# A change to a kernel

A Trainium2 kernel in raw Bass. Each change is traced through the code before it is run; then its result is given, and at the end why.

## The inputs

From the reference program:

~~~python
kernel_name = 'mk_adj_preln_d4_adj_r2_f748b3'
~~~

The reference program's inputs, by name, type and shape:

~~~text
x: float32 [8, 1024, 128]
adj: float32 [8, 1024, 1024]
L0_gnn_fc_w: float32 [128, 1024]
L0_gnn_fc_b: float32 [1024]
L0_gnn_q_w: float32 [128, 1]
L0_gnn_q_b: float32 [1]
L0_gnn_k_w: float32 [128, 1]
L0_gnn_k_b: float32 [1]
L0_gnn_fp_w: float32 [1024, 128]
L0_gnn_fp_b: float32 [128]
L1_gnn_W: float32 [128, 128]
L1_gnn_a: float32 [4, 64]
L2_gnn_epsilon: float32 []
L2_gnn_W1: float32 [128, 512]
L2_gnn_b1: float32 [512]
L2_gnn_rms_weight: float32 [512]
L2_gnn_W2: float32 [512, 128]
L2_gnn_b2: float32 [128]
L3_gnn_W1: float32 [5, 128, 256]
L3_gnn_b1: float32 [5, 256]
L3_gnn_W2: float32 [5, 256, 128]
L3_gnn_b2: float32 [5, 128]
L3_gnn_fusion_w: float32 [5]
~~~

## The kernel

This version passes the check below. Parts that the changes do not touch are left out, as marked.

~~~python
from contextlib import ExitStack
import numpy as np
import concourse.bass as bass
from concourse import mybir
F32 = mybir.dt.float32
BF16 = mybir.dt.bfloat16
ALU = mybir.AluOpType
ACT = mybir.ActivationFunctionType
AX = mybir.AxisListType
B, N, D = 8, 1024, 128
P = 128
NT = N // P
HALF = N // 2
HT = NT // 2
H0, H1 = 8, 4
HD1 = D // H1
# ... lines 17 to 28 left out
UNITS0, UNITS1 = 2 * H0, 2 * H1
QROW, GROW, DROW = 0, 32, 64
ROWS = 96
# ... lines 32 to 35 left out
REST_PE = [(5, "hT1", 0), (6, "rows1", 0), (7, "hW1", 0), (8, "cols1", 0), (8.5, "mean1", 0),
           (11.75, "below1", 0), (100, "below1", 1), (101, "below1", 2),
           (18.5, "hT2", 0), (19.5, "agg2", 0)] + \
          [(a + 4, "tileC", t) for t, a in enumerate(TILE)] + [(a + 3, "tileB", t) for t, a in enumerate(TILE)] + \
          [(a, "tileA", t) for t, a in enumerate(TILE)]
REST_DVE = [(3.5, "final", 0), (3.5, "stats1", 0), (5, "shift1", 0), (7.5, "rows1", 0), (8, "bar1", 0),
            (9.5, "cols1", 0), (9.5, "hW1", 0), (9.5, "mean1", 0), (11.5, "rest1", 0), (11.5, "low1", 0),
            (17.5, "x2", 0), (17.5, "stats2", 0), (18, "shift2", 0), (21.5, "agg2", 0)] + \
# ... lines 44 to 50 stand in the diff
            [(a + 2, "tile_rstd", t) for t, a in enumerate(TILE_AT)]
REST_SP = [(8, "r1", 0), (8, "rb1", 0), (9, "rb1", 1), (12, "rb1", 2), (12, "rb1", 3), (31, "store", 0)]
ADJ_PE = (20.5, 21.5, 22, 22.5, 23.5, 25.5, 27.5, 29)
PREP_PE = [(10.5, "hT0", 0), (104, "rows0", 0), (14.5, "cols0", 0), (15.5, "mean0", 0)] + \
          [(a, "adj", t) for t, a in enumerate(ADJ_PE)]
PREP_DVE = [(8, "stats0", 0), (9, "shift0", 0), (13, "bar0", 0), (14, "rows0", 0), (16, "cols0", 0), (17, "mean0", 0)]
PREP_ACT = [(9, "norm0", 0), (12, "hT0", 0), (14, "rows0", 0)] + \
           [(a, "adj_cast", t) for t, a in enumerate((20.5, 20.5, 21.5, 22, 22.8, 23.8, 24.8, 26.95))] + \
           [(a, "adj_T", t) for t, a in enumerate((21.4, 22.4, 23.1, 23.6, 24.9, 26.9, 28.9, 30))]
PREP_POOL = [(8, "rstd0", 0), (28, "residual", 0)]
PREP_SP = [(5, "x", 0), (14, "r0", 0)] + [(a, "adj", t) for t, a in enumerate((13, 13, 20, 21, 22, 23, 24, 25))]
HEADS_PE = [(4 * (h - 1) + 2 * g, "values", (h, g)) for h in range(1, H0) for g in range(2)]
NEXT_PE = [(28, "values", (0, 0)), (29.5, "values", (0, 1))]
HEADS_ACT = [(4 * (h - 1) + 2 * g + 1, "values", (h, g)) for h in range(1, H0) for g in range(2)]
NEXT_ACT = [(29, "values", (0, 0)), (31, "values", (0, 1))]
# ... lines 66 to 68 left out
def unit_list(with0, with1):
    out = []
    for k in range(UNITS0):
        out += [(0, k)] * with0
# ... lines 73 to 76 left out
class Reuse:
    def __init__(self, *names):
        self.last, self.age = dict.fromkeys(names), dict.fromkeys(names, 0)
    def read_by(self, name, semaphore, per, k, ahead):
        self.last[name], self.age[name] = (semaphore, per, k, ahead), 0
# ... lines 82 to 89 left out
class Iteration:
    def __init__(self, b, parity=None, with0=True, with1=True, prep=True):
        self.parity = b % 2 if parity is None else parity
        self.b, self.with0, self.with1, self.prep = b, with0, with1, prep
        self.first = not with1
        self.setup = isinstance(b, int) and b < 0
        self.units = unit_list(with0, with1)
        self.u0 = 0 if self.first else (b - 1) * len(FULL) + UNITS0
        self.outputs, turn = {}, 0
        for pos in range(POSITIONS):
            if with0:
                self.outputs[0, pos] = turn % 3
                turn += 1
            if pos % 2:
                for _, k in self.after(pos // 2):
                    for part in range(2):
                        self.outputs[1, 2 * k + part] = turn % 3
                        turn += 1
            turn += self.first and pos == 27
    def after(self, k):
        return [(1, i) for i in L1_AFTER.get(k, ())] if self.with1 else []
    def unit(self, layer, k):
        at = self.units.index((layer, k))
        return at % 2, self.u0 + at
    def bank(self, kind, i):
        return self.outputs[kind, i]
    def older(self, at):
        before = [] if self.first else [(0, UNITS0 - 2, 1), (0, UNITS0 - 1, 1)]
        seq = before + [(layer, k, 0) for layer, k in self.units]
        at -= 0 if before else 2
        return (seq[at] if at >= 0 else None), (seq[at + 1] if at + 1 >= 0 else None)
def plan(pos, it, rest, prep, heads=(), follow=(), width=1.0):
    out = []
    if it.with1:
        out += [(p, s, a, it.b - 1) for p, s, a in rest]
    if it.with0:
        out += [(p, s, a, it.b) for p, s, a in heads]
    if it.prep:
        out += [(p, s, a, it.b + 1) for p, s, a in list(prep) + list(follow)]
    return [piece[1:] for piece in sorted((x for x in out if pos <= x[0] < pos + width), key=lambda x: x[0])]
def build(nc, ins, out):
    with ExitStack() as ctx:
        def sb(name, shape, dt=F32):
            return ctx.enter_context(nc.sbuf_tensor(name, shape, dt))
        def pb(name, shape, dt=F32):
            return ctx.enter_context(nc.psum_tensor(name, shape, dt))
        def sem(name):
            return ctx.enter_context(nc.semaphore(name))
# ... lines 138 to 186 left out
        gd1 = sb("gd1", [P, NT, 3 * H1])
# ... lines 188 to 198 left out
        z1 = sb("z1", [P, NT, H1])
        rz1 = sb("rz1", [P, NT, H1])
# ... lines 201 to 207 left out
        h2s = shared[:, 10 * HID:10 * HID + 3 * NT * D // 2].bitcast(BF16).rearrange("p (k t d) -> p k t d", k=3, t=NT)
        V1 = HD1 + 1
        at = [0]
        def part_of_shared(size):
            at[0] += size
            assert at[0] <= 5 * 2 * HID + 3 * NT * D // 2
            return shared[:, at[0] - size:at[0]]
# ... lines 215 to 221 stand in the diff
        psTb = psT[:].bitcast(BF16)
        psS = pb("psS", [P, 2, 512])
        r_dram = (nc.dram_tensor("r0_rows", [B, H0, N], F32).ap(), nc.dram_tensor("r1_rows", [B, H1, N], F32).ap())
        x3_dram = nc.dram_tensor("x3_rows", [B, NODES3, D], F32).ap()
        w_loaded, w_cleared, a_loaded = sem("w_loaded"), sem("w_cleared"), sem("a_loaded")
        set_pe, set_act, set_dve, set_pool = sem("set_pe"), sem("set_act"), sem("set_dve"), sem("set_pool")
        x_loaded, x_kept = sem("x_loaded"), sem("x_kept")
        adj_loaded = [sem(f"adj_loaded{i}") for i in range(2)]
        cast_done, trans_done, adjT_done, empty_done = sem("cast_done"), sem("trans_done"), sem("adjT_done"), [sem(f"empty_done{i}") for i in range(2)]
        ln_v = [sem(f"ln_v{i}") for i in range(3)]
        ln_rstd = [sem(f"ln_rstd{i}") for i in range(3)]
        ln_done = [sem(f"ln_done{i}") for i in range(3)]
        hT_pe = [sem(f"hT_pe{i}") for i in range(3)]
        hT_done = [sem(f"hT_done{i}") for i in range(3)]
        rows_pe = [sem(f"rows_pe{i}") for i in range(2)]
        rows_max = [sem(f"rows_max{i}") for i in range(2)]
        rows_done = [sem(f"rows_done{i}") for i in range(2)]
        r_stored = [sem(f"r_stored{i}") for i in range(2)]
        rb_loaded = [[sem(f"rb{i}_loaded{j}") for j in range(2)] for i in range(2)]
        cols_pe = [sem(f"cols_pe{i}") for i in range(2)]
        cols_done = [sem(f"cols_done{i}") for i in range(2)]
        bar_done = [sem(f"bar_done{i}") for i in range(2)]
        mean_pe = [sem(f"mean_pe{i}") for i in range(2)]
        mean_done = [sem(f"mean_done{i}") for i in range(2)]
        residual = sem("residual")
        p_ready = sem("p_ready")
        values_pe, values_done, hW_pe, hW_done = sem("values_pe"), sem("values_done"), sem("hW_pe"), sem("hW_done")
        out_pe = [sem(f"out_pe{i}") for i in range(3)]
# ... lines 250 to 256 stand in the diff
        agg_pe, agg_done = sem("agg_pe"), sem("agg_done")
        tileA_pe, bias_done, square_done, sv_done, srstd_done = (sem(n) for n in ("tileA_pe", "bias_done", "square_done", "sv_done", "srstd_done"))
        norm_done, tanh_done, gate_done, tileB_pe, gateT_done, x3_done = (sem(n) for n in ("norm_done", "tanh_done", "gate_done", "tileB_pe", "gateT_done", "x3_done"))
        stored = sem("stored")
        passed = sem("passed")
        l3_clear, l3_in, l3_x, l3_v, l3_p, l3_a, l3_t, l3_out = (sem(n) for n in ("l3_clear", "l3_in", "l3_x", "l3_v", "l3_p", "l3_a", "l3_t", "l3_out"))
# ... lines 263 to 270 left out
        def over_batch(eng, body):
# ... lines 272 to 276 left out
            body(Iteration(B, with0=False, prep=False))
# ... lines 278 to 312 left out
        hW_bank = (psT[:], psO[:, 3])
# ... lines 314 to 317 left out
        BALL = ((psT, (0, 1, 2)), (psO[:, 3], (3, 4, 5)), (psT, (6, 7)))
# ... lines 319 to 321 left out
        def _(sp):
# ... lines 323 to 345 left out
            def r_store(layer):
                def go(_, g):
                    sp.wait_ge(rows_done[layer], g * 4 + 2)
                    sp.dma_start(at(r_dram[layer], g), rows[layer][QROW:QROW + (H0, H1)[layer], :]).then_inc(r_stored[layer], 16)
                return go
            def rb_load(layer, h, g, it):
# ... lines 352 to 356 left out
                elif layer == 0 and not it.setup:
# ... lines 358 to 366 left out
            stages = {"x": x_load, "adj": adj_load, "r0": r_store(0), "r1": r_store(1), "store": store}
# ... lines 368 to 374 left out
            for dst, src in weights:
                sp.dma_start(dst, src, allow_slow_non_contiguous=True).then_inc(w_loaded, 16)
# ... lines 377 to 391 left out
            sp.wait_ge(out_pe[1], 2 * UNITS1 * B)
            for dst, src in [(w31, ins["L3_gnn_W1"].rearrange("g p h -> p g h")),
# ... lines 394 to 397 left out
                sp.dma_start(dst, src).then_inc(l3_in, 16)
# ... lines 399 to 413 left out
        def _(pe):
            banks = Reuse("S0", "S1", "T", "G", "O0", "O1", "O2")
            def bank_free(name, b):
                if banks.last[name] is not None:
                    pe.wait_ge(*banks.free(name, b))
# ... lines 419 to 421 left out
            pe.transpose(psO[:, 2, 0:P], w_l1[:], ident[:]).then_inc(set_pe, 1)
# ... lines 423 to 430 left out
            pe.wait_ge(a_loaded, 16 * 2 * H1)
# ... lines 432 to 459 left out
            def score_cols(layer, heads, ahead):
                def go(_, g, it):
                    pe.wait_ge(rows_done[layer], 4 * (g + 1))
                    for half in range(2):
                        bank_free(f"S{half}", it.b)
                        for t in range(HT):
                            lo = P * (HT * half + t)
                            last = pe.transpose(psS[:, half, ROWS * t:ROWS * (t + 1)], rows[layer][:, lo:lo + P], ident[0:ROWS, 0:ROWS])
                        last.then_inc(cols_pe[layer], 1)
                        banks.read_by(f"S{half}", cols_done[layer], 2, half + 1, ahead)
                return go
            def mean(layer, weight, bank, ahead):
                def go(_, g, it):
                    pe.wait_ge(bar_done[layer], g + 1)
                    bank_free(bank, it.b)
                    pe.matmul(mean_bank[layer][:, 0:D], hbar[:], weight[:], start=True, stop=True).then_inc(mean_pe[layer], 1)
                    banks.read_by(bank, mean_done[layer], 1, 1, ahead)
                return go
            def values0(arg, g, it, ahead):
                h, group = arg
                pe.wait_ge(hT_done[0], 2 * (g + 1))
                bank_free("G", it.b)
                for t in range(HT):
                    lo = P * (HT * group + t)
                    last = pe.matmul(psG[:, P * t:P * (t + 1)], h0T[:, 1 - it.parity if h == 0 else it.parity, lo:lo + P], wc[:, h], start=True, stop=True)
                last.then_inc(values_pe, 1)
                banks.read_by("G", values_done, 2 * H0, 2 * h + group + 1, ahead)
            def hW1(_, c, it):
                pe.wait_ge(hT_done[1], 2 * (c + 1))
                bank_free("T", it.b)
                for half in range(2):
                    for t in range(HT):
                        lo = P * (HT * half + t)
                        last = pe.matmul(hW_bank[half][:, P * t:P * (t + 1)], hrT[:, lo:lo + P], w_l1[:], start=True, stop=True)
                    last.then_inc(hW_pe, 1)
                banks.read_by("T", hW_done, 3, 1, -1)
            def adj(t, p, it):
# ... lines 497 to 501 left out
                banks.read_by("T", adjT_done, NT, t + 1, 1)
            def agg2(_, c, it):
                pe.wait_ge(split_pool, 2 * (c + 1))
                pe.wait_ge(split_act, 2 * (c + 1))
                for half in range(2):
                    bank_free(f"S{half}", it.b)
                    for t in range(NT):
                        for part in range(3):
                            last = pe.matmul(psS[:, half], h2s[:, part, t], adjT[:, 1 - it.parity, t, HALF * half:HALF * (half + 1)],
                                             start=(t == 0 and part == 0), stop=(t == NT - 1 and part == 2))
                    last.then_inc(agg_pe, 1)
                    banks.read_by(f"S{half}", agg_done, 2, half + 1, -1)
            def tile_a(t, c, it):
                pe.wait_ge(agg_done, 2 * c + t // HT + 1)
                bank_free(f"S{t % 2}", it.b)
                pe.matmul(psS[:, t % 2], aggT[:, P * t:P * (t + 1)], w1[:], start=True, stop=True).then_inc(tileA_pe, 1)
                banks.read_by(f"S{t % 2}", bias_done, NT, t + 1, -1)
            def tile_b(t, c, it):
# ... lines 520 to 524 left out
                banks.read_by("T", gateT_done, NT, t + 1, -1)
            def tile_c(t, c, it):
# ... lines 527 to 529 left out
                for k in range(KC):
                    last = pe.matmul(psO[:, 3, 0:D], gateT[:, t % 2, k], w2[:, k], start=(k == 0), stop=(k == KC - 1))
                last.then_inc(out_pe[2], 1)
            stages = {"hT0": transposes(0, h0, 1), "hT1": transposes(1, hr, -1), "hT2": transposes(2, hr, -1),
                      "rows0": score_rows(0, 1), "rows1": score_rows(1, -1),
                      "cols0": score_cols(0, H0, 1), "cols1": score_cols(1, H1, -1),
                      "mean0": mean(0, wtot, "T", 1), "mean1": mean(1, w_l1, "S1", -1), "hW1": hW1, "adj": adj,
                      "agg2": agg2, "tileA": tile_a, "tileB": tile_b, "tileC": tile_c}
            def tasks(it, pos, width=0.5):
                for stage, arg, g in plan(pos, it, REST_PE, PREP_PE, HEADS_PE, NEXT_PE, width):
                    if stage == "values":
                        values0(arg, g, it, 1 if arg[0] == 0 else 0)
                    else:
                        stages[stage](arg, g, it)
            def unit0(it, pos):
                k, b = pos // 2, it.b
                buf, n = it.unit(0, k)
                bank = it.bank(0, pos)
# ... lines 548 to 550 left out
                bank_free(f"O{bank}", b)
                for i in range(2):
                    if i == 1:
                        tasks(it, pos + 0.5, 0.25)
                    lo = P * (2 * (pos % 2) + i)
                    for t in range(NT):
                        last = pe.matmul(psO[:, bank, (D + 1) * i:(D + 1) * (i + 1)], pT[:, buf, t, lo:lo + P],
                                         val0[:, (k // 2) % 2, t], start=(t == 0), stop=(t == NT - 1))
                last.then_inc(out_pe[0], 1)
                banks.read_by(f"O{bank}", scaled_done, 2 * UNITS0, pos + 1, 0)
            def unit1(it, k):
                buf, n = it.unit(1, k)
                pe.wait_ge(p_ready, n + 1)
                pe.wait_ge(ab_dve, 2 * it.b)
                for i in range(HT):
                    bank = it.bank(1, 2 * k + i // 2)
                    if i % 2 == 0:
                        bank_free(f"O{bank}", it.b)
                    for t in range(NT):
                        last = pe.matmul(psO[:, bank, 6 * V1 * (i % 2):6 * V1 * (i % 2 + 1)], pT_mask[:, buf, t, P * i:P * (i + 1)],
# ... lines 571 to 577 stand in the diff
                if n != 1:
                    bank_free("T", it.b)
                for slot, i in enumerate(tiles):
                    for t in range(NT):
                        for part in range(3):
                            last = pe.matmul(bank[:, H1 * V1 * slot:H1 * V1 * (slot + 1)].rearrange("p (h c) -> p h c", h=H1),
                                             adjT[:, 1 - it.parity, t, P * i:P * (i + 1)], ab_parts[:, t, :, part, V1:2 * V1],
                                             start=(t == 0 and part == 0), stop=(t == NT - 1 and part == 2))
                last.then_inc(ball_pe, 1)
                if n != 1:
                    banks.read_by("T", ball_done, len(BALL), n + 1, -1)
            stages["below1"] = below1
            def body(it):
                start = dict(banks.last)
                banks.next_iteration()
                for pos in range(POSITIONS):
                    tasks(it, pos)
                    if it.with0:
                        unit0(it, pos)
                    else:
                        tasks(it, pos + 0.5, 0.25)
                    tasks(it, pos + 0.75, 0.25)
                    for k in L1_AFTER.get(pos // 2, ()) if pos % 2 else ():
                        if it.with1:
                            unit1(it, k)
                        tasks(it, 100 + k)
                if it.with1 and it.prep:
                    for name in ("S0", "S1"):
                        banks.read_by(name, cols_done[0], 2, int(name[1]) + 1, 1)
                    banks.read_by("T", adjT_done, NT, NT, 1)
                if it.with0 and it.with1 and it.prep:
                    assert start == banks.last, (start, banks.last)
            it = Iteration(-1, with1=False)
            for stage in ("hT0", "rows0", "cols0"):
                stages[stage](0, 0, it)
# ... lines 613 to 616 left out
            stages["mean0"](0, 0, it)
            over_batch(pe, body)
            bank3 = [psO[:, 0], psO[:, 1], psO[:, 2], psO[:, 3], psG[:], psT[:]]
# ... lines 620 to 660 left out
        def _(dve):
# ... lines 662 to 670 left out
            dve.tensor_copy(wtot[:], psO[:, 2, 0:D]).then_inc(set_dve, 1)
            dve.tensor_tensor(cvec[:], psG[:, 0:D], fpb[:], ALU.add).then_inc(set_dve, 1)
            dve.tensor_tensor(kmax0[0:H0, :], psO[0:H0, 3, 128:130], qkb_in[:], ALU.add).then_inc(set_dve, 1)
            dve.wait_ge(set_dve, 4)
            dve.tensor_reduce(qkb[0][:], kmax0[0:H0, :], AX.X, ALU.add).then_inc(set_dve, 1)
            dve.wait_ge(set_dve, 5)
            def ln_stats(layer, src):
                def go(_, g, it):
# ... lines 679 to 681 left out
                    elif layer == 1:
# ... lines 683 to 694 left out
                    dve.tensor_scalar(veps[layer][:], mv[layer][:, :, 1], LN_EPS, None, ALU.add).then_inc(s, 1)
# ... lines 696 to 702 left out
            def score_shift(layer, heads):
                slope, col = SLOPE[layer], slice(layer, layer + 1)
                k32 = slice(GROW, GROW + heads)
                def go(_, g, it):
                    s, n = rows_max[layer], 3 * g
                    dve.wait_ge(rows_pe[layer], 2 * (g + 1))
                    dve.tensor_reduce(kmax[k32, col], psS[k32], AX.XY, ALU.max).then_inc(s, 1)
# ... lines 710 to 714 left out
                    dve.tensor_tensor(qshift[0:heads, col], kmax0[0:heads, col], qkb[layer][0:heads], ALU.add).then_inc(s, 1)
                return go
            def score_cols(layer, heads):
                def go(_, g, it):
                    dst = gd0[:, 1 - it.parity] if layer == 0 else gd1[:]
                    for half in range(2):
                        dve.wait_ge(cols_pe[layer], 2 * g + half + 1)
                        src = psS[:, half, 0:HT * ROWS].rearrange("p (t k c) -> p t k c", t=HT, k=3)
                        first = 0 if layer else 1
                        dve.tensor_copy(dst[:, HT * half:HT * (half + 1)].rearrange("p t (k h) -> p t k h", k=3 - first),
                                        src[:, :, first:3, 0:heads]).then_inc(cols_done[layer], 1)
                return go
            def bar(layer):
                def go(_, g, it):
                    dve.wait_ge(hT_done[layer], 2 * (g + 1))
                    dve.tensor_scalar(hbar[:], hsum[:, layer, 0:1].to_broadcast([P, D]), hsum[:, layer, 1:2], 1.0 / N,
                                      ALU.add, ALU.mult).then_inc(bar_done[layer], 1)
# ... lines 732 to 737 left out
            def hW1(_, c, it):
                dve.wait_ge(cols_done[1], 2 * (c + 1))
                for half in range(2):
                    dve.wait_ge(hW_pe, 2 * c + half + 1)
                    tiles = slice(HT * half, HT * (half + 1))
                    dve.tensor_tensor(ab[:, tiles, :, 1, 0:HD1], hW_bank[half].rearrange("p (t h d) -> p t h d", t=HT, h=H1),
                                      gd1[:, tiles, 2 * H1:3 * H1].unsqueeze(3).to_broadcast([P, HT, H1, HD1]),
                                      ALU.mult).then_inc(hW_done, 1)
                dve.tensor_copy(ab[:, :, :, 1, HD1], gd1[:, :, 2 * H1:3 * H1]).then_inc(hW_done, 1)
# ... lines 747 to 752 left out
            def final(_, c, it):
# ... lines 754 to 756 left out
                dve.scalar_tensor_tensor(xr[:], fin[:], 0.5, x_keep[:], ALU.mult, ALU.add).then_inc(fin_b, 1)
            def x2(_, c, it):
                dve.wait_ge(att_done, UNITS1 * (c + 1))
                dve.tensor_scalar(z1[:], z1[:], TINY, None, ALU.max).then_inc(z1_done, 1)
                dve.wait_ge(z1_done, 3 * c + 1)
                dve.reciprocal(rz1[:], z1[:]).then_inc(z1_done, 1)
                dve.wait_ge(z1_done, 3 * c + 2)
                heads = att[:].rearrange("p t (h d) -> p (t h) d", h=H1)
                dve.tensor_tensor(heads, heads, rz1[:].rearrange("p t h -> p (t h)").unsqueeze(2).to_broadcast([P, NT * H1, HD1]),
                                  ALU.mult).then_inc(z1_done, 1)
                dve.wait_ge(z1_done, 3 * c + 3)
                dve.wait_ge(empty_done[1], 2 * (c + 1))
                dve.tensor_tensor(xr[:], xr[:], att[:], ALU.add).then_inc(x2_done, 1)
            def agg2(_, c, it):
                dve.wait_ge(hT_done[2], 2 * (c + 1))
                for half in range(2):
                    dve.wait_ge(agg_pe, 2 * c + half + 1)
                    cols = slice(HALF * half, HALF * (half + 1))
                    dve.tensor_tensor(aggT[:, cols], psS[:, half], hrT[:, cols], ALU.add).then_inc(agg_done, 1)
            def tile_bias(t, c, it):
# ... lines 777 to 779 left out
                dve.tensor_tensor(hb[:, t % 2], psS[:, t % 2], b1c[:], ALU.add).then_inc(bias_done, 1)
# ... lines 781 to 786 left out
            def tile_gate(t, c, it):
# ... lines 788 to 790 left out
                dve.scalar_tensor_tensor(gate[:, t % 2], th[:, t % 2], 1.0, uu[:, t % 2], ALU.add, ALU.mult).then_inc(gate_done, 1)
            def tile_out(t, c, it):
                dve.wait_ge(out_pe[2], NT * c + t + 1)
                dve.wait_ge(b2_done, c + 1)
                dve.tensor_tensor(xr[:, t], psO[:, 3, 0:D], xr[:, t], ALU.add).then_inc(x3_done, 1)
            stages = {"stats0": ln_stats(0, x_in), "stats1": ln_stats(1, xr), "stats2": ln_stats(2, xr),
                      "shift0": ln_shift(0), "shift1": ln_shift(1), "shift2": ln_shift(2),
                      "rows0": score_shift(0, H0), "rows1": score_shift(1, H1),
                      "cols0": score_cols(0, H0), "cols1": score_cols(1, H1), "bar0": bar(0), "bar1": bar(1),
                      "mean0": mean(0, mean0), "mean1": mean(1, mean1), "hW1": hW1,
                      "final": final, "rest1": rest1, "low1": low1, "x2": x2, "agg2": agg2,
                      "bias": tile_bias, "norm": tile_norm, "gate": tile_gate, "out": tile_out}
            def divide(it, i, ago=0):
                bank = Iteration(1).bank(0, i) if ago else it.bank(0, i)
                n = 2 * UNITS0 * (it.b - ago) + i
                dve.wait_ge(out_pe[0], n + 1)
                dve.tensor_scalar(z0[:, i % 4], psO[:, bank, 0:2 * (D + 1)].rearrange("p (i c) -> p i c", i=2)[:, :, D],
# ... lines 808 to 820 stand in the diff
                rb = (rb0, rb1)[layer]
                if part == 0:
                    if bufs.last[f"P{buf}"] is not None:
                        dve.wait_ge(*bufs.free(f"P{buf}", it.b))
                    per = (H0, H1)[layer] // 2
                    dve.wait_ge(rb_loaded[layer][h % 2], 16 * (per * g + h // 2 + 1))
                    if k == 0:
                        dve.wait_ge(cols_done[layer], 2 * (g + 1))
                    if layer == 0 and k < 2:
                        dve.wait_ge(adjT_done, NT * g + HT * (half + 1))
                g_j = gd0[:, it.parity] if layer == 0 else gd1
                dst, how = (pT_mask, ALU.is_lt) if layer else (pT, ALU.max)
                first = H1 if layer else 0
                for t in range(HT * part, HT * (part + 1)):
# ... lines 835 to 838 left out
                if part == 1:
                    last.then_inc(p_ready, 1)
                    if layer == 0:
                        bufs.read_by(f"P{buf}", out_pe[0], 2 * UNITS0, 2 * k + 2, 0)
                    else:
                        bufs.read_by(f"P{buf}", out_pe[1], 2 * UNITS1, 2 * k + 2, -1)
            def older_outputs(it, at, part):
# ... lines 846 to 857 stand in the diff
                if not it.with0:
                    for i in (2 * UNITS0 - 3, 2 * UNITS0 - 2, 2 * UNITS0 - 1):
                        divide(it, i, 1)
                for pos in range(POSITIONS):
                    for stage, arg, g in plan(pos, it, REST_DVE, PREP_DVE, width=0.5):
                        stages[stage](arg, g, it)
                    if it.with0:
                        older_outputs(it, it.units.index((0, pos // 2)), pos % 2)
                        weights_half(it, 0, pos // 2, pos % 2)
                    for stage, arg, g in plan(pos + 0.5, it, REST_DVE, PREP_DVE, width=0.5):
                        stages[stage](arg, g, it)
                    if pos % 2:
                        for _, k in it.after(pos // 2):
                            for part in range(2):
# ... lines 872 to 884 stand in the diff
            for stage in ("stats0", "shift0", "rows0", "cols0", "bar0", "mean0"):
                stages[stage](0, 0, it)
            over_batch(dve, body)
            dve.wait_ge(out_pe[1], 2 * UNITS1 * B)
            dve.memset(a3, 0.0)
            dve.memset(x3, 0.0).then_inc(l3_clear, 1)
            deg3, z3, dg3, nz3, dinv3 = (small3[:, 10 * i:10 * (i + 1)] for i in range(5))
# ... lines 892 to 894 left out
            step = sem("l3_step")
# ... lines 896 to 908 left out
            dve.tensor_scalar(veps[0][:, 0:2], mv3[:, :, 1], LN_EPS, None, ALU.add).then_inc(l3_v, 1)
# ... lines 910 to 916 left out
            dve.tensor_tensor(ai3, a3, ident[:].unsqueeze(1).to_broadcast([P, 2, P]), ALU.add).then_inc(step, 1)
# ... lines 918 to 922 left out
            dve.tensor_reduce(deg3, agm, AX.X, ALU.add).then_inc(step, 1)
# ... lines 924 to 926 left out
            dve.tensor_tensor(dg3, deg3, z3, ALU.add).then_inc(l3_v, 1)
            dve.tensor_scalar(nz3, z3, -1.0, 1.0, ALU.mult, ALU.add).then_inc(step, 1)
            dve.tensor_reduce(mx3, fw3, AX.X, ALU.max, negate=True).then_inc(l3_v, 1)
# ... lines 930 to 933 left out
            dve.tensor_tensor(aiT3, psS[:, 1, 0:2 * P].rearrange("p (m j) -> p m j", m=2),
                              ident[:].unsqueeze(1).to_broadcast([P, 2, P]), ALU.add).then_inc(l3_v, 1)
# ... lines 936 to 939 left out
            def conv_out(dst, width, bias, banks3, per):
                for m in range(2):
                    for g in range(NG):
                        last = dve.scalar_tensor_tensor(dst[:, m, g, 0:width], banks3[m][g // per][:, width * (g % per):width * (g % per + 1)],
                                                        dinv3[:, 2 * g + m:2 * g + m + 1], bias[:, g], ALU.mult, ALU.add)
                return last
            dve.wait_ge(l3_t, 3)
            wide = [[psO[:, 0], psO[:, 1], psO[:, 2]], [psO[:, 3], psG[:], psT[:]]]
# ... lines 948 to 955 left out
            narrow = [[psO[:, 0], psO[:, 1]], [psO[:, 2], psO[:, 3]]]
# ... lines 957 to 959 left out
            for g in range(NG):
                dve.wait_ge(step, 11 + g)
                last = dve.scalar_tensor_tensor(x3, y32[:, :, g, 0:D], wm3[:, g:g + 1], x3, ALU.mult, ALU.add)
                last.then_inc(step if g < NG - 1 else l3_v, 1)
        @block.scalar
        def _(act):
            act.wait_ge(w_loaded, 16 * WEIGHTS)
            act.wait_ge(set_pe, 1)
            act.activation(h0T[:, 0], psO[:, 0:2].rearrange("p a n -> p (a n)"), ACT.Copy).then_inc(set_act, 1)
            act.activation(hrT[:, 0:P], psO[:, 2, 0:P], ACT.Copy).then_inc(set_act, 1)
            act.activation(identb[:], ident[:], ACT.Copy).then_inc(set_act, 1)
            act.wait_ge(set_pe, 2)
            act.wait_ge(w_cleared, 2)
            act.activation(wc[:].rearrange("p h d -> p (h d)"), psO[:, 0:2].rearrange("p a n -> p (a n)"), ACT.Copy).then_inc(set_act, 1)
            act.wait_ge(set_dve, 4)
            qk = psO[:, 3, 0:2 * H0].rearrange("p (h k) -> p h k", k=2)
            act.activation(wqk[0][:, 0:H0], qk[:, :, 0], ACT.Copy)
            act.activation(wqk[0][:, 32:32 + H0], qk[:, :, 1], ACT.Copy).then_inc(set_act, 1)
            act.activation(wqk[1][:], psO[:, 3, 64:104], ACT.Copy).then_inc(set_act, 1)
            act.activation(w2[:], w2[:], ACT.Copy, scale=0.5).then_inc(set_act, 1)
            def norm(layer, src, dst):
                def go(_, g, it):
# ... lines 982 to 984 left out
                    for t in range(NT):
                        last = act.activation(dst[:, t], src[:, t], ACT.Relu, bias=nshift[layer][:, t:t + 1],
# ... lines 987 to 989 left out
            def hT(layer):
                def go(_, g, it):
                    for half in range(2):
                        act.wait_ge(hT_pe[layer], 2 * g + half + 1)
                        cols = slice(HALF * half, HALF * (half + 1))
                        if layer < 2:
                            dst = hrT if layer else h0T[:, 1 - it.parity]
                            act.activation(dst[:, cols], psS[:, half], ACT.Copy, accum_out=hsum[:, layer, half:half + 1]
                                           ).then_inc(hT_done[layer], 1)
                        else:
                            act.activation(hrT[:, cols], psS[:, half], ACT.Copy, scale=eps_c[:]).then_inc(hT_done[layer], 1)
# ... lines 1001 to 1018 left out
            def values0(arg, g, it):
                h, group = arg
# ... lines 1021 to 1023 left out
                if group == 0:
                    act.activation(val0[:, h % 2, :, D], cols[:, :, H0 + h], ACT.Copy)
                for t in range(HT):
                    tile = HT * group + t
                    last = act.activation(val0[:, h % 2, tile, 0:D], psG[:, P * t:P * (t + 1)], ACT.Copy,
                                          scale=cols[:, tile, H0 + h:H0 + h + 1])
                last.then_inc(values_done, 1)
            def high1(_, c, it):
                act.wait_ge(a_done, c + 1)
                act.activation(ab_part(0), ab_flat, ACT.Copy).then_inc(ab_act, 1)
# ... lines 1034 to 1044 stand in the diff
                    act.wait_ge(empty_done[0], 3 * p)
                if not it.setup or t >= 2:
                    act.wait_ge(trans_done, NT * p + t - 1)
                act.activation(adj_bf[:, t % 2], adj_raw[:, t % 2], ACT.Copy, accum_out=deg[:, t:t + 1]).then_inc(cast_done, 1)
            def adj_T(t, p, it):
                act.wait_ge(trans_done, NT * p + t + 1)
                act.activation(adjT[:, 1 - it.parity, :, P * t:P * (t + 1)], psTb.rearrange("p (j i) -> p j i", j=NT), ACT.Copy
# ... lines 1052 to 1055 left out
            def split_hi(_, c, it):
                act.wait_ge(ln_done[2], c + 1)
                act.activation(h2s[:, 0], hr[:], ACT.Copy).then_inc(split_act, 1)
            def split_mid(_, c, it):
                act.wait_ge(split_pool, 2 * c + 1)
                act.activation(h2s[:, 1], att[:], ACT.Copy).then_inc(split_act, 1)
# ... lines 1062 to 1071 left out
            def tile_gateT(t, c, it):
                act.wait_ge(tileB_pe, NT * c + t + 1)
                if t >= 2:
                    act.wait_ge(out_pe[2], NT * c + t - 1)
                act.activation(gateT[:, t % 2].rearrange("p k n -> p (k n)"), psT[:], ACT.Copy).then_inc(gateT_done, 1)
            stages = {"norm0": norm(0, x_in, h0), "norm1": norm(1, xr, hr), "norm2": norm(2, xr, hr),
                      "hT0": hT(0), "hT1": hT(1), "hT2": hT(2),
# ... lines 1079 to 1084 stand in the diff
                act.wait_ge(rz_done, n + 1)
                if not (it.first and i < 4):
                    act.wait_ge(acc_done, n - 3)
                for j in range(2):
                    last = act.activation(scaled[:, i % 4, j], psO[:, bank, (D + 1) * j:(D + 1) * j + D], ACT.Copy,
                                          scale=rz0[:, i % 4, j:j + 1])
                last.then_inc(scaled_done, 1)
            def older_outputs(it, at, part):
# ... lines 1093 to 1113 stand in the diff
            adj_cast(0, 0, it)
            adj_cast(1, 0, it)
            values0((0, 0), 0, it)
            values0((0, 1), 0, it)
            for t in range(NT):
                adj_T(t, 0, it)
                if t + 2 < NT:
# ... lines 1121 to 1125 left out
            act.activation(h3T, psS[:, 0, 0:2 * P].rearrange("p (m j) -> p m j", m=2), ACT.Copy).then_inc(l3_a, 1)
            wide = [[psO[:, 0], psO[:, 1], psO[:, 2]], [psO[:, 3], psG[:], psT[:]]]
# ... lines 1128 to 1130 left out
            for m in range(2):
                for g in range(NG):
                    last = act.activation(sup[:, m, g], wide[m][g // 2][:, HID3 * (g % 2):HID3 * (g % 2 + 1)], ACT.Copy,
# ... lines 1134 to 1137 left out
            for n in range(5):
                dst = y3T[:, 512 * n:512 * (n + 1)] if n < 4 else y3Tb[:, 0:512]
                last = act.activation(dst, flat[n], ACT.Copy)
            last.then_inc(l3_a, 1)
            act.wait_ge(l3_t, 5)
            narrow = [[psO[:, 0], psO[:, 1]], [psO[:, 2], psO[:, 3]]]
            for m in range(2):
                for g in range(NG):
                    last = act.activation(sup2_of(m, g), narrow[m][g // 4][:, D * (g % 4):D * (g % 4 + 1)], ACT.Copy,
# ... lines 1147 to 1149 left out
        def _(pool):
# ... lines 1151 to 1157 left out
            def add_residual(_, p, it):
# ... lines 1159 to 1164 left out
                pool.tensor_tensor(h0[:], h0[:], cvec[:].unsqueeze(1).to_broadcast([P, NT, D]), ALU.add).then_inc(empty_done[0], 1)
# ... lines 1166 to 1170 left out
                pool.tensor_tensor(h0[:], h0[:], att[:], ALU.add).then_inc(residual, 1)
            def above1(_, c, it):
                pool.wait_ge(hW_done, 3 * (c + 1))
                pool.tensor_tensor(ab[:, :, :, 0].rearrange("p t h c -> p (t h) c"), ab[:, :, :, 1].rearrange("p t h c -> p (t h) c"),
                                   gd1[:, :, H1:2 * H1].unsqueeze(3).to_broadcast([P, NT, H1, V1]), ALU.mult).then_inc(a_done, 1)
            def empty1(_, c, it):
# ... lines 1177 to 1181 left out
                pool.tensor_tensor(xr[:], xr[:], fin[:], ALU.add).then_inc(empty_done[1], 1)
            def keep_x(_, b, it):
# ... lines 1184 to 1187 left out
                pool.tensor_scalar(x_keep[:], x_in[:], 0.5, None, ALU.add).then_inc(x_kept, 1)
# ... lines 1189 to 1194 left out
            def add_b2(_, c, it):
                pool.wait_ge(ln_done[2], c + 1)
                pool.tensor_tensor(xr[:], xr[:], b2c[:].unsqueeze(1).to_broadcast([P, NT, D]), ALU.add).then_inc(b2_done, 1)
            def tile_rstd(t, c, it):
                n = NT * c + t + 1
                pool.wait_ge(square_done, n)
                pool.sem_inc(passed, 1)
                pool.tensor_scalar(sv[:, t:t + 1], ss[:, t:t + 1], 1.0 / HID, RMS_EPS, ALU.mult, ALU.add).then_inc(sv_done, 1)
                pool.wait_ge(sv_done, n)
                pool.tensor_tensor(srstd[:, t:t + 1], sv[:, t:t + 1], mhalf[:, 0:1], ALU.pow).then_inc(srstd_done, 1)
            stages = {"rstd0": ln_power(0), "rstd1": ln_power(1), "rstd2": ln_power(2), "residual": add_residual,
                      "keep_x": keep_x, "empty1": empty1, "above1": above1, "split": split, "b2": add_b2, "tile_rstd": tile_rstd}
# ... lines 1207 to 1221 stand in the diff
                g = it.b - ago
                n = 2 * UNITS0 * g + i
                tiles = slice(2 * (i % 4), 2 * (i % 4) + 2)
                pool.wait_ge(scaled_done, n + 1)
                if i < 4:
                    pool.wait_ge(residual, g + 1)
                    if not it.first:
                        pool.wait_ge(fin_tanh, g)
                    pool.tensor_tensor(acc[:, tiles], scaled[:, i % 4], h0[:, tiles], ALU.add).then_inc(acc_done, 1)
                else:
                    pool.wait_ge(acc_done, n - 3)
                    pool.tensor_tensor(acc[:, tiles], scaled[:, i % 4], acc[:, tiles], ALU.add).then_inc(acc_done, 1)
            def older_outputs(it, at, part):
                two, one = it.older(at)
                if part == 0 and two and two[0] == 0:
                    accumulate(it, two[1] * 2 + 1, two[2])
                if part == 0 and two and two[0] == 1:
                    mix(it, two[1])
                if part == 1 and one and one[0] == 0:
                    accumulate(it, 2 * one[1], one[2])
            def body(it):
                if not it.with0:
                    for i in (2 * UNITS0 - 3, 2 * UNITS0 - 2, 2 * UNITS0 - 1):
                        accumulate(it, i, 1)
                for pos in range(POSITIONS):
                    for stage, arg, g in plan(pos, it, REST_POOL, PREP_POOL, HEADS_POOL):
                        stages[stage](arg, g, it)
                    if not it.with0 and pos % 2:
                        for _, k in it.after(pos // 2):
                            mix(it, k)
                    if it.with0:
                        older_outputs(it, it.units.index((0, pos // 2)), pos % 2)
                        if pos % 2:
                            for _, k in it.after(pos // 2):
                                for part in range(2):
                                    older_outputs(it, it.units.index((1, k)), part)
            it = Iteration(-1, with1=False)
            for stage in ("rstd0", "residual"):
                stages[stage](0, 0, it)
# ... lines 1261 to 1267 left out
def kernel(**inputs):
# ... lines 1269 to 1271 left out
    for g, nodes in enumerate(GROUPS):
# ... lines 1273 to 1293 left out
~~~

## The check

Each version is built for the chip and then run in the instruction-level simulator with its race detector on. The run must end, and the outputs must be finite and agree with the reference within bounds. A version can fail by a data race, a semaphore race, a deadlock, NaN or inf, wrong values, a read of memory that it has not written, or a refusal by the build. The simulator fills memory that was never written with NaN and refuses most reads of bytes that still belong to an earlier tile. The race detector takes semaphore waits and drains, with what follows from them, as order. Queue order serves between TensorE's matmuls and transposes, except in the row-tile case below; on another engine it does not order a compute instruction's write after an earlier compute instruction's read, whatever the distance. It also counts as data races, when nothing orders them, two engines on one PSUM bank and 32-partition quadrant, reads included; two matmuls from different row tiles of one tiling mode into one bank and quadrant; and two Pool instructions in which different Q7 cores both read or both write the same 16 partitions, the cores being counted from each operand's start partition. A wait on an engine's compute instruction covers its earlier compute instructions. Most reads of SBUF or PSUM bytes last written under another tensor's name are refused, padding included.

## Change 1, to the kernel above

~~~diff
--- before.py
+++ after.py
@@ -44,7 +44,7 @@
            [(a + 6, "out", t) for t, a in enumerate(TILE_AT)] + [(a + 4, "gate", t) for t, a in enumerate(TILE_AT)] + \
            [(a + 3, "norm", t) for t, a in enumerate(TILE_AT)] + [(a + 2, "bias", t) for t, a in enumerate(TILE_AT)]
 REST_ACT = [(3, "final", 0), (5, "norm1", 0), (7, "hT1", 0), (8, "rows1", 0), (10, "high1", 0), (11, "mid1", 0),
-            (12, "below1", 0), (18, "norm2", 0), (18, "split_hi", 0), (19, "split_mid", 0), (20, "hT2", 0)] + \
+            (100, "below1", 0), (101, "below1", 1), (102, "below1", 2), (18, "norm2", 0), (18, "split_hi", 0), (19, "split_mid", 0), (20, "hT2", 0)] + \
            [(a + 4.5, "gateT", t) for t, a in enumerate(TILE_AT)] + [(a + 3, "tanh", t) for t, a in enumerate(TILE_AT)] + \
            [(a + 2, "square", t) for t, a in enumerate(TILE_AT)]
 REST_POOL = [(4, "rstd1", 0), (10, "above1", 0), (13, "empty1", 0), (18, "rstd2", 0), (18, "split", 0), (19, "b2", 0)] + \
@@ -215,7 +215,8 @@
         ab = part_of_shared(NT * H1 * 2 * V1).rearrange("p (t h k c) -> p t h k c", t=NT, h=H1, k=2)
         ab_parts = part_of_shared(NT * H1 * 3 * V1).bitcast(BF16).rearrange("p (t h n c) -> p t h n c", t=NT, h=H1, n=3)
         ball = part_of_shared(NT * H1 * V1).rearrange("p (t h c) -> p t h c", t=NT, h=H1)
-        us = sb("us", [P, 2, HT, 2, V1])
+        us = part_of_shared(HT * 2 * V1).rearrange("p (i c) -> p i c", i=HT)
+        raw = sb("raw", [P, 3, 2, 6 * V1])
         psO = pb("psO", [P, 4, 512])
         psG = pb("psG", [P, 512])
         psT = pb("psT", [P, 512])
@@ -250,7 +251,7 @@
         z_done, rz_done = sem("z_done"), sem("rz_done")
         a_done, ab_act, ab_dve = sem("a_done"), sem("ab_act"), sem("ab_dve")
         ball_pe, ball_done = sem("ball_pe"), sem("ball_done")
-        u_done, mix_done, z1_done = sem("u_done"), sem("mix_done"), sem("z1_done")
+        raw_done, mix_done, z1_done = sem("raw_done"), sem("mix_done"), sem("z1_done")
         scaled_done, acc_done, att_done = sem("scaled_done"), sem("acc_done"), sem("att_done")
         fin_tanh, fin_b = sem("fin_tanh"), sem("fin_b")
         x2_done, split_act, split_pool, b2_done = sem("x2_done"), sem("split_act"), sem("split_pool"), sem("b2_done")
@@ -571,7 +572,7 @@
                                          ab_parts[:, t, k // 2].rearrange("p n c -> p (n c)"), start=(t == 0), stop=(t == NT - 1))
                     if i % 2:
                         last.then_inc(out_pe[1], 1)
-                        banks.read_by(f"O{bank}", u_done, 2 * UNITS1, 2 * k + i // 2 + 1, -1)
+                        banks.read_by(f"O{bank}", raw_done, 2 * UNITS1, 2 * k + i // 2 + 1, -1)
             def below1(n, c, it):
                 pe.wait_ge(ab_dve, 2 * (c + 1))
                 bank, tiles = BALL[n]
@@ -808,13 +809,6 @@
                                   TINY, None, ALU.max).then_inc(z_done, 1)
                 dve.wait_ge(z_done, n + 1)
                 dve.reciprocal(rz0[:, i % 4], z0[:, i % 4]).then_inc(rz_done, 1)
-            def gather(it, k, part):
-                n = UNITS1 * (it.b - 1) + k
-                if part == 0 and k >= 2:
-                    dve.wait_ge(att_done, n - 1)
-                dve.wait_ge(out_pe[1], 2 * n + part + 1)
-                src = psO[:, it.bank(1, 2 * k + part), 0:12 * V1].rearrange("p (i n c) -> p i c n", i=2, n=3)
-                dve.tensor_reduce(us[:, k % 2, 2 * part:2 * part + 2].rearrange("p i k c -> p i (k c)"), src, AX.X, ALU.add).then_inc(u_done, 1)
             def weights_half(it, layer, k, part):
                 h, half, g = k // 2, k % 2, it.b - layer
                 buf, n = it.unit(layer, k)
@@ -846,12 +840,8 @@
                 two, one = it.older(at)
                 if part == 0 and two and two[0] == 0:
                     divide(it, 2 * two[1] + 1, two[2])
-                if part == 0 and two and two[0] == 1:
-                    gather(it, two[1], 1)
                 if part == 1 and one and one[0] == 0:
                     divide(it, 2 * one[1], one[2])
-                if part == 1 and one and one[0] == 1:
-                    gather(it, one[1], 0)
             def body(it):
                 start = dict(bufs.last)
                 bufs.next_iteration()
@@ -872,13 +862,6 @@
                                 if it.with0:
                                     older_outputs(it, it.units.index((1, k)), part)
                                 weights_half(it, 1, k, part)
-                            if not it.with0:
-                                for part in range(2):
-                                    if k >= 1:
-                                        gather(it, k - 1, part)
-                        if it.after(pos // 2) and not it.with0 and k == UNITS1 - 1:
-                            for part in range(2):
-                                gather(it, k, part)
                 if it.with0 and it.with1 and it.prep:
                     assert start == bufs.last, (start, bufs.last)
             it = Iteration(-1, with1=False)
@@ -1034,11 +1017,11 @@
             def mid1(_, c, it):
                 act.wait_ge(ab_dve, 2 * c + 1)
                 act.activation(ab_part(1), ab_flat, ACT.Copy).then_inc(ab_act, 1)
-            def below1(_, c, it):
-                for n, (bank, tiles) in enumerate(BALL):
-                    act.wait_ge(ball_pe, len(BALL) * c + n + 1)
-                    act.activation(ball[:, tiles[0]:tiles[-1] + 1].rearrange("p t h c -> p (t h c)"), bank[:, 0:H1 * V1 * len(tiles)],
-                                   ACT.Copy).then_inc(ball_done, 1)
+            def below1(n, c, it):
+                bank, tiles = BALL[n]
+                act.wait_ge(ball_pe, len(BALL) * c + n + 1)
+                act.activation(ball[:, tiles[0]:tiles[-1] + 1].rearrange("p t h c -> p (t h c)"), bank[:, 0:H1 * V1 * len(tiles)],
+                               ACT.Copy).then_inc(ball_done, 1)
             def adj_cast(t, p, it):
                 act.wait_ge(adj_loaded[t % 2], 16 * (HT * p + t // 2 + 1))
                 if not it.setup:
@@ -1079,6 +1062,14 @@
                       "rows0": score_rows(0, H0), "rows1": score_rows(1, H1), "values": values0,
                       "high1": high1, "mid1": mid1, "below1": below1, "adj_cast": adj_cast, "adj_T": adj_T, "final": final, "split_hi": split_hi, "split_mid": split_mid,
                       "square": tile_square, "tanh": tile_tanh, "gateT": tile_gateT}
+            def take(it, k, part):
+                n = UNITS1 * (it.b - 1) + k
+                act.wait_ge(out_pe[1], 2 * n + part + 1)
+                q = 2 * k + part
+                if q >= 3:
+                    act.wait_ge(mix_done, 6 * (UNITS1 * (it.b - 1) + (q - 3) // 2) + 2 * ((q - 3) % 2) + 2)
+                act.activation(raw[:, q % 3].rearrange("p i c -> p (i c)"),
+                               psO[:, it.bank(1, 2 * k + part), 0:12 * V1], ACT.Copy).then_inc(raw_done, 1)
             def scale_out(it, i, ago=0):
                 n = 2 * UNITS0 * (it.b - ago) + i
                 bank = Iteration(1).bank(0, i) if ago else it.bank(0, i)
@@ -1093,21 +1084,30 @@
                 two, one = it.older(at)
                 if part == 0 and two and two[0] == 0:
                     scale_out(it, two[1] * 2 + 1, two[2])
+                if part == 0 and two and two[0] == 1:
+                    take(it, two[1], 1)
                 if part == 1 and one and one[0] == 0:
                     scale_out(it, 2 * one[1], one[2])
+                if part == 1 and one and one[0] == 1:
+                    take(it, one[1], 0)
+            def tasks(it, pos):
+                for stage, arg, g in plan(pos, it, REST_ACT, PREP_ACT, HEADS_ACT, NEXT_ACT):
+                    stages[stage](arg, g, it)
             def body(it):
                 if not it.with0:
                     for i in (2 * UNITS0 - 3, 2 * UNITS0 - 2, 2 * UNITS0 - 1):
                         scale_out(it, i, 1)
                 for pos in range(POSITIONS):
-                    for stage, arg, g in plan(pos, it, REST_ACT, PREP_ACT, HEADS_ACT, NEXT_ACT):
-                        stages[stage](arg, g, it)
+                    tasks(it, pos)
                     if it.with0:
                         older_outputs(it, it.units.index((0, pos // 2)), pos % 2)
-                        if pos % 2:
-                            for _, k in it.after(pos // 2):
-                                for part in range(2):
-                                    older_outputs(it, it.units.index((1, k)), part)
+                    for _, k in it.after(pos // 2) if pos % 2 else ():
+                        for part in range(2):
+                            if it.with0:
+                                older_outputs(it, it.units.index((1, k)), part)
+                            else:
+                                take(it, k, part)
+                        tasks(it, 100 + k)
             it = Iteration(-1, with1=False)
             for stage in ("norm0", "hT0", "rows0"):
                 stages[stage](0, 0, it)
@@ -1207,15 +1207,24 @@
             def mix(it, k):
                 h, tiles = k // 2, slice(HT * (k % 2), HT * (k % 2 + 1))
                 n = UNITS1 * (it.b - 1) + k
-                s, m = mix_done, 2 * n
-                above, below = us[:, k % 2, :, 0], us[:, k % 2, :, 1]
+                s, m = mix_done, 6 * n
+                above, below = us[:, :, 0:V1], us[:, :, V1:2 * V1]
+                if k >= 1:
+                    pool.wait_ge(att_done, n)
+                for part in range(2):
+                    half = us[:, 2 * part:2 * part + 2]
+                    pieces = [raw[:, (2 * k + part) % 3, :, 2 * V1 * j:2 * V1 * (j + 1)] for j in range(3)]
+                    pool.wait_ge(raw_done, 2 * n + part + 1)
+                    pool.tensor_tensor(half, pieces[0], pieces[1], ALU.add).then_inc(s, 1)
+                    pool.wait_ge(s, m + 2 * part + 1)
+                    pool.tensor_tensor(half, half, pieces[2], ALU.add).then_inc(s, 1)
                 if k == 0:
                     pool.wait_ge(ball_done, len(BALL) * it.b)
-                pool.wait_ge(u_done, 2 * n + 2)
+                pool.wait_ge(s, m + 4)
                 pool.tensor_tensor(below, ball[:, tiles, h], below, ALU.subtract).then_inc(s, 1)
-                pool.wait_ge(s, m + 1)
+                pool.wait_ge(s, m + 5)
                 pool.tensor_tensor(below, below, gd1[:, tiles, h:h + 1].to_broadcast([P, HT, V1]), ALU.mult).then_inc(s, 1)
-                pool.wait_ge(s, m + 2)
+                pool.wait_ge(s, m + 6)
                 pool.tensor_tensor(att[:, tiles, HD1 * h:HD1 * (h + 1)], above[:, :, 0:HD1], below[:, :, 0:HD1], ALU.add)
                 pool.tensor_tensor(z1[:, tiles, h], above[:, :, HD1], below[:, :, HD1], ALU.add).then_inc(att_done, 1)
             def accumulate(it, i, ago=0):
~~~

### Trace

**Step 1, the hunks in order.**
- `REST_ACT`: the single ACT stage `below1` at 12 becomes three stages at 100, 101 and 102.
- Buffers: `us` loses its double buffer and moves into `shared` as `[P, 4, 66]`. `raw` `[P, 3, 2, 198]` is new.
- Semaphores: `raw_done` replaces `u_done`.
- PE `unit1`: banks O0..O2 are released by `raw_done`.
- DVE: `gather` and all its calls go, with its waits on `att_done` and `out_pe[1]`.
- ACT `below1`: one `n` per call.
- ACT `take`: copies a psO bank to `raw[q % 3]`, waiting on `out_pe[1]` and, from q = 3, on `mix_done`.
- ACT `older_outputs` and `body`: calls of `take`, then `tasks(it, 100 + k)` after each layer-1 unit.
- Pool `mix`: four adds from `raw` into `us`; `mix_done` goes from 2 to 6 per unit.

**Step 2, space and shapes.** H1 = 4, HD1 = 32, V1 = 33, UNITS1 = 8. The shared parts are `ab` 2112, `ab_parts` 3168, `ball` 1056 and `us` 264, in all 6600 words. If HID is 512, as `psT[:]` copied whole into `gateT` suggests, the assert allows 5120 + 1536 = 6656. `raw` takes 4752 B and the old `us` gives back 2112 B, a growth of 2640 B; the full total is in left-out lines. One unit half writes 2 × 198 = 396 columns of a bank, which is `12 * V1`, and `raw[:, q % 3]` flattens to 396. The pieces `2 * V1 * j` match `"p n c -> p (n c)"` with c = 66. Shapes agree.

**Step 3, engine rules.** Is any new operand illegal? `take` reads PSUM on ScalarE, which may do so. The Pool adds read only SBUF fp32, so the rule in the Trainium skill's "PSUM — Partial Sum Buffer" that GpSimd cannot touch PSUM is respected.

**Step 4, `mix_done` arithmetic.** With m = 6n, part 0 raises it to m+1 and m+2, part 1 to m+3 and m+4, subtract to m+5, mult to m+6. The waits m+1, m+3, m+4, m+5 and m+6 match. In `take`, slot q is reused after q-3; the value for part 0 of that unit is +2 and for part 1 is +4, each after both adds of that part. The formula names the right readers.

**Step 5, write after read on `us`.** Can unit k overwrite `us` while unit k-1 still reads it? `if k >= 1: pool.wait_ge(att_done, n)` orders that. It also makes mix(k) depend on the whole of mix(k-1), its `ball_done` wait included. For k = 0 the chain is `raw_done`, `out_pe[1]`, `ab_dve` and DVE, whose earlier `x2` waited for `att_done` 8(c+1). The overlap with `h2s[:, 2]` follows PE's `agg2` by the same PE order. Both are covered.

**Step 6, `raw` across iterations.** Slots q = 0, 1, 2 carry no `mix_done` wait. `take` waits on `out_pe[1]`, and PE's `pe.wait_ge(ab_dve, 2 * it.b)` brings in DVE's wait on all earlier `att_done`. Ordered.

**Step 7, banks O0..O2.** One `raw_done` per half gives 16 per iteration, against `2 * UNITS1` and `2 * k + i // 2 + 1`. The release count is right, and DVE no longer touches the layer-1 outputs.

**Step 8, middle iteration, a possible cycle.** Mix(0) waits on `ball_done` 3b, which needs ACT's `below1(2)`, issued after the slot of unit (1,2). Which take first needs mix(1)? q = 5, that is take(2,1), with q-3 = 2. With layer 0 present, take(2,1) comes from `two`, two units after (1,2), so `below1(2)` is already issued. For take(1,1), q = 3, the value needed is 6n0+2, reached by mix(0) before its `ball_done` wait. PE's `below1(2)` needs `ball_done` only for the first T read, and ACT issues that after (1,0). `L1_AFTER` is left out, but this holds for any increasing order. No cycle here.

**Step 9, last iteration, b = 8.** `body(Iteration(B, with0=False, prep=False))` runs ACT's other branch: `take(it, k, part)` for both parts, then `tasks(it, 100 + k)`. So ACT issues:
- k = 0: take q = 0, 1; `below1(0)`.
- k = 1: take q = 2; take q = 3; `below1(1)`.
- k = 2: take q = 4; take q = 5; only then `below1(2)`.

Pool issues mix(0), mix(1) and so on through `mix(it, k)`.

**Step 10, the values.** n for k = 0 is 8·7 = 56, m = 336. Pool does the four adds after `raw_done` 113 and 114; `mix_done` reaches 340. Take q = 3 needs 6·56 + 0 + 2 = 338 and passes. Take q = 4 needs 336 + 2 + 2 = 340 and passes. Pool then meets `pool.wait_ge(ball_done, len(BALL) * it.b)`, which is 24. Seven earlier iterations gave 21, and `below1(0)` and `below1(1)` give 23.

Take q = 5 needs 6·(56 + 1) + 0 + 2 = 344. Mix(0) without `ball_done` stops at 340, and mix(1) stands behind it on Pool, besides its own wait for `att_done` 57. The missing 24th `ball_done` is the increment of `below1(2)`, behind take q = 5 in ACT's in-order queue.

**Step 11, is there another way out?** Does another place issue `below1(2)` earlier? The only entry is `(102, "below1", 2)`, reached by `tasks(it, 100 + k)` with k = 2; positions below 32 never select it. Does anything else increment `ball_done` or `mix_done`? The printed increments are those of ACT `below1` and Pool `mix` alone. PE can finish its third ball product, since `ball_done` 22 frees bank T, but that does not move ACT. The cycle is closed: ACT take(2,1) → Pool mix(1) → Pool mix(0) → ACT `below1(2)`.

**Step 12, weighing.** Copies, shapes, counts and bank releases hold, and iterations with layer 0 run through. The tail iteration puts take q = 5 ahead of `below1(2)`, and the stop depends on no timing. No earlier race or build refusal follows from the printed lines; the unseen SBUF total is a small remaining doubt. The forecast is a deadlock in the last iteration, with ACT waiting for `mix_done` 344 and Pool for `ball_done` 24.

Verdict before the run: it deadlocks (chance of passing: 3 in 100).

### Result

The version deadlocked.

~~~text
DeadlockException: Deadlock detected!
simulate(): machine quiescent with 42 timeline(s) still parked — deadlock:
  core 0 I-12375: parked on SemWait { wait: SyncWait { sync_type: semaphore, id: 170, ant_name: Some("mix_done"), wait_mode: sem_ge_imm, wait_value: Some(344), wait_reg: None }, receive_overhead_ns: 8 }
  core 0 I-14095: parked on SemWait { wait: SyncWait { sync_type: semaphore, id: 168, ant_name: Some("ball_done"), wait_mode: sem_ge_imm, wait_value: Some(24), wait_reg: None }, receive_overhead_ns: 8 }
  core 0 I-643: parked on SemWait { wait: SyncWait { sync_type: semaphore, id: 193, ant_name: Some("x3_done"), wait_mode: sem_ge_imm, wait_value: Some(64), wait_reg: None }, receive_overhead_ns: 0 }
  core 0 I-6845: parked on SemWait { wait: SyncWait { sync_type: semaphore, id: 169, ant_name: Some("raw_done"), wait_mode: sem_ge_imm, wait_value: Some(118), wait_reg: None }, receive_overhead_ns: 29 }
[cut]
~~~

## Trying a fix

Steps 9 to 11 found this fault. The message, cut after four waits, shows ACT's `take` for q = 5 parked on `mix_done` 344 and Pool's first `mix` on `ball_done` 24. Issuing `below1(2)` before that `take` breaks the cycle; stage position 101 does it.

~~~diff
--- before.py
+++ after.py
@@ -45,5 +45,5 @@
            [(a + 3, "norm", t) for t, a in enumerate(TILE_AT)] + [(a + 2, "bias", t) for t, a in enumerate(TILE_AT)]
 REST_ACT = [(3, "final", 0), (5, "norm1", 0), (7, "hT1", 0), (8, "rows1", 0), (10, "high1", 0), (11, "mid1", 0),
-            (100, "below1", 0), (101, "below1", 1), (102, "below1", 2), (18, "norm2", 0), (18, "split_hi", 0), (19, "split_mid", 0), (20, "hT2", 0)] + \
+            (100, "below1", 0), (101, "below1", 1), (101, "below1", 2), (18, "norm2", 0), (18, "split_hi", 0), (19, "split_mid", 0), (20, "hT2", 0)] + \
            [(a + 4.5, "gateT", t) for t, a in enumerate(TILE_AT)] + [(a + 3, "tanh", t) for t, a in enumerate(TILE_AT)] + \
            [(a + 2, "square", t) for t, a in enumerate(TILE_AT)]
~~~

After unit 1, ACT copies ball products 1 and 2 in list order, so `ball_done` reaches 24 before q = 4 and 5. PE issues the third product after unit 1; bank T, which it needs, is released by ACT's earlier `below1(0)`. The new risk is that ACT waits for PE one unit sooner in middle iterations, which the two-unit lag of outputs appears to allow. Left-out layer-3 reuse of buffers remains a smaller doubt. Chance of passing: 84 in 100.

The patched version passed the check.

The pass confirms that no wait in the tail now blocks ACT for good and that the earlier `ball_pe` wait in iterations with layer 0 neither deadlocks nor races; the patched version was not run on a chip. The patch cures the fault and keeps the whole change. It gives up the slack of one unit between PE's third ball product and its copy, in every iteration with layer 1. The tail branch of `body` on ACT was another place to mend.

## Why change 1 failed

The deciding rule is that a wait holds everything behind it in an engine's queue. The Trainium skill's PSUM page calls the ScalarE and GpSimdE queues strict FIFO, and its hang page lists unsatisfiable semaphore waits as a cause.

Before the change no printed line of ACT waited on a semaphore that Pool's `mix` raises: DVE's `gather` did, through `att_done`, and ACT copied all three ball products in one stage. A chip would hang too (not run).

The trace in hindsight. Steps 9 and 10 decided it and hold: the tail order on ACT and the counts. Recounted: 6600 words in `shared`, 2640 B of growth, 338 and 340 for q = 3 and q = 4, and 22 for bank T. The result settles the doubt of step 12 about space: the failing version was built and simulated, so the unseen total fitted. Step 2 took HID as 512 by inference, and step 8 rested on an increasing order of the left-out `L1_AFTER`. Its claim that this holds for any increasing order is too wide: it looked only at the takes. ACT's `scale_out` also waits, by `act.wait_ge(acc_done, n - 3)`, for Pool's `accumulate`, which can stand behind mix(0) and its `ball_done` wait. With enough layer-0 units between (1,0) and (1,2), that wait would stand ahead of `below1(2)` and close a cycle. The failing run got through the iterations with layer 0 to the tail, so the order actually used closes no such cycle. The patched version copies the third ball product one unit earlier in those iterations too, and passed.

To carry over. When a consumer moves to another engine's in-order queue and its buffer is recycled by a later engine, write out both queues for the tail iteration too, and check that no recycling wait stands ahead of an increment that the recycling engine must receive before it can give that release.
